# A change to a kernel

A Trainium2 kernel in raw Bass. Each change is traced through the code before it is run; then its result is given, and at the end why.

## The inputs

From the reference program:

~~~python
kernel_name = 'mk_early_fusion_d2_tok_img768_r4_ed4753'
~~~

The reference program's inputs, by name, type and shape:

~~~text
x: float32 [2, 32, 128, 128]
txt: float32 [2, 32, 192]
L0_tok_conv_w: float32 [128, 32, 8, 8]
L0_tok_conv_b: float32 [128]
L0_tok_ln1_g: float32 [2, 128]
L0_tok_ln1_b: float32 [2, 128]
L0_tok_qkv_w: float32 [2, 128, 1536]
L0_tok_out_w: float32 [2, 512, 128]
L0_tok_out_b: float32 [2, 128]
L0_tok_ln2_g: float32 [2, 128]
L0_tok_ln2_b: float32 [2, 128]
L0_tok_ff1_w: float32 [2, 128, 512]
L0_tok_ff1_b: float32 [2, 512]
L0_tok_ff2_w: float32 [2, 512, 128]
L0_tok_ff2_b: float32 [2, 128]
L0_tok_lnf_g: float32 [128]
L0_tok_lnf_b: float32 [128]
L0_tok_head_w: float32 [128, 192]
L0_tok_head_b: float32 [192]
L0_attn_w_qkv: float32 [576, 192]
L0_attn_w_proj: float32 [192, 192]
L0_attn_b_proj: float32 [192]
L0_ffn_norm_w: float32 [192]
L0_ffn_router_w: float32 [8, 192]
L0_ffn_gate_w: float32 [8, 384, 192]
L0_ffn_up_w: float32 [8, 384, 192]
L0_ffn_down_w: float32 [8, 192, 384]
L1_attn_ln1_g: float32 [8, 192]
L1_attn_ln1_b: float32 [8, 192]
L1_attn_qw: float32 [8, 12, 16, 16]
L1_attn_qb: float32 [8, 12, 16]
L1_attn_kw: float32 [8, 12, 16, 16]
L1_attn_kb: float32 [8, 12, 16]
L1_attn_vw: float32 [8, 12, 16, 16]
L1_attn_vb: float32 [8, 12, 16]
L1_attn_ln2_g: float32 [8, 192]
L1_attn_ln2_b: float32 [8, 192]
L1_attn_w1: float32 [8, 768, 192]
L1_attn_b1: float32 [8, 768]
L1_attn_w2: float32 [8, 192, 768]
L1_attn_b2: float32 [8, 192]
L1_ffn_gate_weight: float32 [8, 192]
L1_ffn_w1: float32 [8, 192, 768]
L1_ffn_b1: float32 [8, 768]
L1_ffn_w2: float32 [8, 768, 192]
L1_ffn_b2: float32 [8, 192]
~~~

## The kernel

This version passes the check below. Parts that the changes do not touch are left out, as marked.

~~~python
from contextlib import ExitStack
import numpy as np
import concourse.bass as bass
from concourse import mybir
F32 = mybir.dt.float32
F32R = mybir.dt.float32r
I32 = mybir.dt.int32
ALU = mybir.AluOpType
ACT = mybir.ActivationFunctionType
AX = mybir.AxisListType
B = 2
D = 192
CH = (128, 64)
TILE = 96
NT = 3
TILES = B * NT
TOK = NT * TILE
IMG = 256
DT, T_LAYERS, T_HEADS, T_DH, T_FF = 128, 2, 8, 64, 512
# ... lines 20 to 26 left out
HEADS, DH = 12, 16
E1, F1, F1C = 8, 384, 3
LAYERS, MLP, MLPC = 8, 768, 6
HALF = D // 2
# ... lines 31 to 48 left out
def build(nc, a, out):
# ... lines 50 to 54 left out
    with ctx:
# ... lines 56 to 61 left out
        rank8 = sb("rank8", [TILE, 1, E1])
# ... lines 63 to 68 left out
        H = sb("H", [TILE, TILES, D])
# ... lines 70 to 82 left out
        normed = sem("normed")
# ... lines 84 to 87 left out
        NORM_A = 2 * T_LAYERS + 1
        NORM_M = NORM_A + 1
        NORM_R = NORM_M + 2
        NORM_E = NORM_R + 1
        TURN_A = NORM_A
# ... lines 93 to 101 left out
            def step(ins):
                n[0] += 1
                ins.then_inc(signal, 1)
                dve.wait_ge(signal, base + n[0])
            return step, n
        def norm_stats(dve, step, src, rows, norm, rms=False):
# ... lines 108 to 114 left out
            if rms:
                step(last)
                step(nc.vector.tensor_tensor(veps[:, :], mv[:, :, 0], mv[:, :, 0], ALU.mult))
                step(nc.vector.tensor_tensor(mv[:, :, 1], mv[:, :, 1], veps[:, :], ALU.add))
                last = nc.vector.memset(mv[:, :, 0], 0.0)
            last.then_inc(var_ready, 1)
        def norm_rstd(pool, norm, eps, n_step):
            pool.wait_ge(var_ready, norm + 1)
            nc.gpsimd.tensor_tensor(veps[:, :], mv[:, :, 1], eps[:, :], ALU.add).then_inc(pool_step, 1)
            pool.wait_ge(pool_step, n_step + 1)
            nc.gpsimd.tensor_tensor(rstd[:, :], veps[:, :], minus_half[:, :], ALU.pow).then_inc(rstd_ready, 1)
        def norm_apply(dve, src, dst, rows, norm):
            dve.wait_ge(rstd_ready, norm + 1)
            for i in range(TILES):
                r = rows[i % NT]
                nc.vector.tensor_scalar(dst(i), src(i), mv[0:r, i, 0:1], rstd[0:r, i:i + 1],
                                        ALU.subtract, ALU.mult).then_inc(normed, 1)
# ... lines 132 to 142 left out
        def turned_out(dve, tokens, chunks, base, gain=None, shift=None, first=4):
            for b in range(B):
                for c in range(chunks):
# ... lines 146 to 148 left out
                    if gain is None:
                        ins = nc.vector.tensor_copy(xT[0:n, c, b, 0:tokens], src)
                    elif shift is None:
                        ins = nc.vector.tensor_scalar(xT[0:n, c, b, 0:tokens], src, gain(c), None, ALU.mult)
                    else:
                        ins = nc.vector.tensor_scalar(xT[0:n, c, b, 0:tokens], src, gain(c), shift(c),
                                                      ALU.mult, ALU.add)
# ... lines 156 to 160 left out
        router_w = sb("router_w", [128, 2, E1])
        gate_up_w = sb("gate_up_w", [128, 2, 2 * F1])
        down_w = sb("down_w", [128, F1C, D])
# ... lines 164 to 167 left out
        l_qkv_w = sb("l_qkv_w", [128, 2, 3 * HALF])
# ... lines 169 to 230 left out
        def tokenizer_sync(sp):
# ... lines 232 to 241 left out
            for b in range(B):
                sp.dma_start(H[T_ROWS[2]:TILE, b * NT + 2, :], a["txt"][b]).then_inc(txt_in, 16)
        def tokenizer_tensor(pe):
# ... lines 245 to 258 left out
            for l in range(T_LAYERS):
                turn(pe, xn, T_ROWS, 1, normed, 2 * l * TILES)
# ... lines 261 to 333 left out
                turn(pe, xn, T_ROWS, 1, normed, (2 * l + 1) * TILES)
# ... lines 335 to 350 left out
            turn(pe, xn, T_ROWS, 1, normed, 2 * T_LAYERS * TILES)
# ... lines 352 to 396 left out
        def tokenizer_vector(dve):
            def step(ins):
                linked(dve, ins)
# ... lines 400 to 407 left out
            for l in range(T_LAYERS):
# ... lines 409 to 424 left out
                for i in range(TILES):
# ... lines 426 to 428 left out
                    step(nc.vector.tensor_reduce(tq_max[0:r, i, :], q, AX.X, ALU.add))
                    step(nc.vector.reciprocal(tq_sum[0:r, i, :], tq_max[0:r, i, :]))
                    nc.vector.tensor_tensor(q, q, tq_sum[0:r, i, :].unsqueeze(2).to_broadcast([r, T_HEADS, T_DH]),
                                            ALU.mult).then_inc(tq_norm, 1)
                dve.wait_ge(tk_exp, (l + 1) * B * IC)
                step(nc.vector.reciprocal(tk_rec[:, :, :], tk_sum[:, :, :]))
                for b in range(B):
                    for c in range(IC):
                        dve.wait_ge(tctx_done, (l * B + b) * IC + c + 1)
                        nc.vector.scalar_tensor_tensor(tctx[:, b, c, :], bank[:, c, 0:128], tk_rec[:, c, b:b + 1],
                                                       head64[:, :], ALU.mult, ALU.mult).then_inc(tctx_ready, 1)
                rb = l * 2 * DT
                for i in range(TILES):
                    r = T_ROWS[i % NT]
                    last = nc.vector.tensor_tensor(tok_tile(X, i), tok_tile(X, i), t_rows[0:r, rb:rb + DT], ALU.add)
                step(last)
                for i in range(TILES):
                    r = T_ROWS[i % NT]
                    dve.wait_ge(tproj_done, l * TILES + i + 1)
                    last = nc.vector.tensor_tensor(tok_tile(X, i), tok_tile(X, i), bank[0:r, i % 4, 0:DT], ALU.add)
# ... lines 449 to 454 left out
                for i in range(TILES):
                    r = T_ROWS[i % NT]
                    last = nc.vector.tensor_tensor(tok_tile(X, i), tok_tile(X, i), t_rows[0:r, rb + DT:rb + 2 * DT], ALU.add)
                step(last)
                for i in range(TILES):
                    r = T_ROWS[i % NT]
                    dve.wait_ge(tff2_done, l * TILES + i + 1)
                    nc.vector.tensor_tensor(tok_tile(X, i), tok_tile(X, i), bank[0:r, 6 + i % 2, 0:DT],
                                            ALU.add).then_inc(x_ready, 1)
# ... lines 464 to 468 left out
            for i in range(TILES):
                r = T_ROWS[i % NT]
                dve.wait_ge(tff2_done, T_TILES + i + 1)
                nc.vector.tensor_tensor(H[0:r, i, :], bank[0:r, i % 4, 0:D], t_rows[0:r, T_LAYERS * 2 * DT:], ALU.add).then_inc(x_ready, 1)
# ... lines 473 to 489 left out
        down_parts = lb("down_parts", [128, 2, F1C, D], F32R)
        m_in = lb("m_in", [TILE, TILES, D])
        m_prob = lb("m_prob", [TILE, E1, TILES])
        m_work = lb("m_work", [TILE, TILES, E1])
        m_pick = lb("m_pick", [TILE, TILES, E1])
        m_rest = lb("m_rest", [TILE, TILES, E1])
        m_p = lb("m_p", [TILE, TILES, E1])
# ... lines 497 to 507 left out
        pT = rb("pT", [128, 2, TOK])
        pT_parts = rb("pT_parts", [128, 2, 2, TOK], F32R)
        qk_w_parts = rb("qk_w_parts", [128, 2, 2, 2 * HALF], F32R)
        qk_parts = rb("qk_parts", [HALF, 2, 4, TOK], F32R)
        qk_stack = rb("qk_stack", [128, B, HEADS, 2, TOK], F32R)
        minus_max = rb("minus_max", [TILE, NT, HEADS], F32R)
        shift_rows = rb("shift_rows", [HEADS // 2, 2, TOK], F32R)
        probs = rb("probs", [128, 4, 2, TOK])
        v_ext = rb("v_ext", [128, TILES, HEADS, 32])
# ... lines 517 to 519 left out
        o_tmp = rb("o_tmp", [TILE, NT, 4, DH])
# ... lines 521 to 536 left out
        def attn_tensor(pe):
            turn(pe, xn, full, 2, normed, NORM_A * TILES)
# ... lines 539 to 596 left out
        def attn_vector(dve):
            def step(ins):
                linked(dve, ins)
            dve.wait_ge(txt_in, 16 * B)
            dve.wait_ge(x_ready, T_TILES + TILES)
            norm_stats(dve, step, lambda i: H[:, i, :], full, NORM_A)
            norm_apply(dve, lambda i: H[:, i, :], lambda i: xn[:, i, :], full, NORM_A)
            turned_out(dve, TOK, 2, turn_base(TURN_A, 0))
            dve.wait_ge(a_in, 80)
            step(nc.vector.tensor_tensor(H[:, :, :], H[:, :, :], a_row[:, :].unsqueeze(1).to_broadcast([TILE, TILES, D]), ALU.add))
            for i in range(TILES):
                dve.wait_ge(tv_copied, T_TILES + i + 1)
                nc.vector.scalar_tensor_tensor(a_kabs[:, i, :], a_kv[:, i, 0:D], -1.0, a_kv[:, i, 0:D],
                                               ALU.mult, ALU.max).then_inc(a_kabs_ready, 1)
            for m in range(2):
                n = CH[m]
                dve.wait_ge(a_qT_ready, m + 1)
                nc.vector.tensor_reduce(a_qsum[0:n, m, :], a_qT[0:n, m, :, :], AX.X, ALU.add, apply_absolute_value=True)
            for b in range(B):
                for m in range(2):
# ... lines 617 to 622 left out
                    step(nc.vector.tensor_tensor(a_rec[0:n, b, m:m + 1], a_ksum[0:n, b, m:m + 1],
                                                 a_qsum[0:n, m, b:b + 1], ALU.mult))
                    nc.vector.scalar_tensor_tensor(a_ctx[0:n, b, m, 0:n], bank[0:n, m, 0:n], a_rec[0:n, b, m:m + 1],
                                                   head16[0:n, 0:n], ALU.mult, ALU.mult).then_inc(tctx_ready, 1)
            for i in range(TILES):
                dve.wait_ge(tproj_done, T_TILES + i + 1)
                nc.vector.tensor_tensor(H[:, i, :], H[:, i, :], bank[0:TILE, i % 4, 0:D], ALU.add).then_inc(x_attn, 1)
# ... lines 630 to 648 left out
        MIDS = [(m, slice(0, B)) for m in range(F1C - 1)] + [(F1C - 1, slice(b, b + 1)) for b in range(B)]
# ... lines 650 to 660 left out
        def mix_sync_loop(sp):
            with sp.Fori(0, E1 - 1) as e:
# ... lines 663 to 666 left out
        def turn_twice(pe, norm):
            for b in range(B):
                for c in range(2):
                    for j in range(NT):
                        i = b * NT + j
                        if c == 0:
                            pe.wait_ge(normed, norm * TILES + i + 1)
# ... lines 674 to 698 left out
        def mix_tensor(pe):
# ... lines 700 to 702 left out
            for i in range(TILES):
                b, j = divmod(i, NT)
                last = two_chunks(bank[0:TILE, 6, i * E1:(i + 1) * E1], lambda c: xT[:, c, b, j * TILE:(j + 1) * TILE],
# ... lines 706 to 708 left out
            with pe.Fori(0, E1) as e:
                pe.wait_ge(w_lo, 2 * e + 1)
                for m in range(F1C):
                    for up, signal in ((0, gate_done), (1, up_done)):
                        u = 2 * m + up
                        if u == 3 or u == 5:
                            pe.wait_ge(silu_done, e * F1C + (u - 3) // 2 + 1)
# ... lines 716 to 722 left out
                for i in range(TILES):
# ... lines 724 to 727 left out
                    for c in range(F1C):
                        if j == 0 and c == (F1C - 1 if b == 0 else 0):
                            pe.wait_ge(mid_lo, e * len(MIDS) + F1C + b)
                        elif i == 0 and c == 0:
                            pe.wait_ge(mid_lo, e * len(MIDS) + F1C - 1)
                        for x, w in ((0, 0), (0, 1), (1, 0)):
                            last = nc.tensor.matmul(bank[0:TILE, 6 + i % 2, 0:D], hid_parts[:, x * F1C + c, b, tokens],
                                                    down_parts[:, w, c, :], start=(c == 0 and x + w == 0),
                                                    stop=(c == F1C - 1 and x == 1))
                    last.then_inc(down_done, 1)
        def mix_scalar(act):
# ... lines 739 to 749 left out
            def run(e, last):
                for m in range(F1C):
                    if m >= 1:
                        high(e, m - 1)
                    act.wait_ge(gate_done, e * F1C + m + 1)
                    if m >= 2:
                        act.wait_ge(mid_lo, e * len(MIDS) + m - 1)
                    nc.scalar.activation(siluT[:, m % 2, :, :], bank[:, 2 * (2 * m % 3):2 * (2 * m % 3) + 2, 0:TOK],
                                         ACT.Silu).then_inc(silu_done, 1)
                for k in range(F1C - 1, len(MIDS)):
                    high(e, k)
                if not last:
                    act.wait_ge(up_done, e * F1C + F1C)
                    weights_high(e + 1, False)
                    act.wait_ge(down_done, e * TILES + TILES)
                    weights_high(e + 1, True)
            weights_high(0, False)
            weights_high(0, True)
            input_high(act, 1)
            act.wait_ge(exp8_in, 1)
            nc.scalar.activation(m_work[:, :, :], m_work[:, :, :], ACT.Exp).then_inc(exp8_done, 1)
            with act.Fori(0, E1 - 1) as e:
                run(e, False)
            run(E1 - 1, True)
        def mix_pool(pool):
            norm_rstd(pool, NORM_M, eps5, NORM_M)
            norm_rstd(pool, NORM_M + 1, eps6, NORM_M + 1)
        def softmax8(dve, step, logits, mixture, shape):
            step(nc.vector.tensor_reduce(m_one[:, :], logits, AX.X, ALU.max))
            nc.vector.tensor_tensor(m_work[:, :, :], logits, m_one[:, :].unsqueeze(2).to_broadcast(shape),
                                    ALU.subtract).then_inc(exp8_in, 1)
            dve.wait_ge(exp8_done, mixture)
            step(nc.vector.tensor_reduce(m_one[:, :], m_work[:, :, :], AX.X, ALU.add))
            step(nc.vector.reciprocal(m_two[:, :], m_one[:, :]))
            step(nc.vector.tensor_tensor(m_p[:, :, :], m_work[:, :, :], m_two[:, :].unsqueeze(2).to_broadcast(shape), ALU.mult))
        def mix_vector(dve):
            def step(ins):
                linked(dve, ins)
            shape = [TILE, TILES, E1]
            def weights_low(e, down, quarter=None):
                raw, parts = (down_w, down_parts) if down else (gate_up_w, gate_up_parts)
                if down or quarter == 0:
                    dve.wait_ge(w_hi, 2 * e + 1 + down)
                c, n = (slice(0, F1C), slice(0, D)) if down else (quarter // 2, slice(quarter % 2 * F1, (quarter % 2 + 1) * F1))
                last = nc.vector.tensor_tensor(parts[:, 1, c, n], raw[:, c, n], parts[:, 0, c, n].bitcast(F32), ALU.subtract)
                if down or quarter == 3:
                    last.then_inc(w_lo, 1)
            def low(e, k):
                m, b = MIDS[k]
# ... lines 799 to 806 stand in the diff
                    nc.vector.tensor_tensor(siluT[:, m % 2, b, :], siluT[:, m % 2, b, :], bank[:, s + b.start:s + b.stop, 0:TOK],
                                            ALU.mult).then_inc(mid_ready, 1)
                    if m < F1C - 1:
                        low(e, k)
                for k in range(F1C - 1, len(MIDS)):
                    low(e, k)
                for i in range(TILES):
                    dve.wait_ge(down_done, e * TILES + i + 1)
                    nc.vector.scalar_tensor_tensor(H[:, i, :], bank[0:TILE, 6 + i % 2, 0:D],
                                                   m_prob[:, bass.ds(e, 1), i:i + 1].rearrange("p e i -> p (e i)")
                                                   if not last else m_prob[:, e, i:i + 1], H[:, i, :],
                                                   ALU.mult, ALU.add).then_inc(m_added, 1)
                    if i < 4 and not last:
                        weights_low(e + 1, False, i)
# ... lines 821 to 829 stand in the diff
                    dve.wait_ge(turned, turn_base(TURN_A, 1) + 2 * b + c + 1)
# ... lines 831 to 840 stand in the diff
            def best(src, dst):
                step(nc.vector.tensor_reduce(m_one[:, :], src[:, :, :], AX.X, ALU.max))
                step(nc.vector.tensor_tensor(m_work[:, :, :], src[:, :, :], m_one[:, :].unsqueeze(2).to_broadcast(shape),
                                             ALU.is_equal))
                step(nc.vector.tensor_tensor(m_work[:, :, :], m_work[:, :, :], rank, ALU.mult))
# ... lines 846 to 857 stand in the diff
        def pair(name):
            return [sem(f"{name}{b}") for b in range(B)]
        l_qkv_in = sem("l_qkv_in")
        l_pvec_in = sem("l_pvec_in")
        l_mvec_in = sem("l_mvec_in")
        w1_in = sem("w1_in")
        w2_in = sem("w2_in")
        presets = sem("presets")
        layer_link = sem("layer_link")
        l_var = pair("l_var")
        l_eps = pair("l_eps")
        l_rstd = pair("l_rstd")
        l_normed = pair("l_normed")
        l_turned = pair("l_turned")
        p_high = pair("p_high")
        p_ready = pair("p_ready")
        P_HIGH, P_READY, P_WEIGHTS = (3, 2), (5, 4), (1, 0)
        xT_up = pair("xT_up")
        qk_done = pair("qk_done")
        hi_ready = pair("hi_ready")
        lo_ready = pair("lo_ready")
        q_cleared = pair("q_cleared")
        stacked = pair("stacked")
        v_done = pair("v_done")
        v_ready = pair("v_ready")
        row_scores = pair("row_scores")
        row_taken = pair("row_taken")
        shift_turned = pair("shift_turned")
        shift_copied = pair("shift_copied")
        shift_in = [[sem(f"shift_in{b}{c}") for c in range(2)] for b in range(B)]
        scores_done = pair("scores_done")
# ... lines 889 to 954 left out
        def half(s, b, n, mlp_of, project_of):
            o = 1 - b
            for u in range(ROWS):
# ... lines 958 to 960 left out
                if mlp_of is not None:
# ... lines 962 to 975 left out
            if mlp_of is not None:
                for k in range(ROWS - DOWN_AT, DOWNS):
                    s.down(o, mlp_of, k)
            if project_of is not None:
                s.norm(o, project_of, 0)
            s.scores(b, n, 0)
            for k in range(STEPS):
# ... lines 983 to 987 left out
                if project_of is not None:
# ... lines 989 to 1005 left out
                if project_of is not None and k == QUERY_AT - 2:
# ... lines 1007 to 1030 left out
        def load_qkv(sp, n):
            sp.dma_start(l_qkv_w[0:HALF, :, :].rearrange("p c n -> p (c n)"), one("qkv", n)).then_inc(l_qkv_in, 16)
# ... lines 1033 to 1044 left out
        def layers_sync_loop(sp):
            class Sync(Steps):
                def stack(self, b, n, c):
# ... lines 1048 to 1051 left out
                    for part, pick in enumerate(picks):
                        heads = slice(c * HEADS // 2, (c + 1) * HEADS // 2)
                        sp.dma_start(qk_stack[DH * part:DH * (part + 1), b, heads, :, :].bitcast(F32),
                                     qk_parts[:, c, pick, :].bitcast(F32)).then_inc(stacked[b], 16)
                def shift(self, b, n, c):
                    sp.wait_ge(shift_copied[b], 2 * n + c + 1)
                    sp.dma_start(qk_stack[SHIFT_ROW:SHIFT_ROW + 1, b, c * HEADS // 2:(c + 1) * HEADS // 2, 0, :].bitcast(F32),
# ... lines 1059 to 1074 left out
            with sp.Fori(0, LAYERS - 1) as n:
# ... lines 1076 to 1083 left out
            with sp.Fori(0, E2 - 1) as e:
                sp.wait_ge(w_lo, e * 2 + 2 * E1 + 1)
                load_w1(sp, e + LAYERS + 1)
                sp.dma_start(w1[64:128, 1, :], one("w1_b", e + LAYERS + 1)).then_inc(w1_in, 16)
                sp.wait_ge(w_lo, e * 2 + 2 * E1 + 2)
                load_w2(sp, e + LAYERS + 1)
        def layers_tensor(pe):
            class Tensor(Steps):
                def turn(self, b, n, second):
                    chunks = CH if second else (HALF, HALF)
# ... lines 1094 to 1101 left out
                def query(self, b, n, u):
# ... lines 1103 to 1107 left out
                    for w, x in ((0, 0), (0, 1), (1, 0)):
                        last = nc.tensor.matmul(bank[0:HALF, SIDE + which, 0:TOK],
                                                qk_w_parts[:, w, c, which * HALF:(which + 1) * HALF], pT_parts[:, x, c, :],
                                                start=(w + x == 0), stop=(w == 1))
                    last.then_inc(qk_done[b], 1)
                def values(self, b, n, j):
# ... lines 1114 to 1117 left out
                    for c in range(2):
                        last = nc.tensor.matmul(bank[0:TILE, SIDE + j % 2, c * HALF:(c + 1) * HALF],
                                                pT[:, c, j * TILE:(j + 1) * TILE], l_qkv_w[:, c, 2 * HALF:3 * HALF],
                                                start=True, stop=True)
                    last.then_inc(v_done[b], 1)
                def row(self, b, n, u):
# ... lines 1124 to 1128 left out
                    for r in range(2):
                        last = nc.tensor.matmul(bank[0:TILE, 2 * (u % 2) + r, 0:TOK],
                                                qk_stack[:, b, 2 * g + r, 0, j * TILE:(j + 1) * TILE],
                                                qk_stack[:, b, 2 * g + r, 1, :],
# ... lines 1133 to 1142 left out
                def scores(self, b, n, k):
                    quad, t = divmod(k, NT)
                    for h in range(2):
# ... lines 1146 to 1153 left out
                        for r in range(2):
                            last = nc.tensor.matmul(bank[0:TILE, 2 * (u % 2) + r, 0:TOK],
                                                    qk_stack[:, b, 2 * g + r, 1, t * TILE:(t + 1) * TILE],
                                                    qk_stack[:, b, 2 * g + r, 0, :],
                                                    start=True, stop=True)
                        last.then_inc(scores_done[b], 1)
                def weigh(self, b, n, k):
# ... lines 1161 to 1166 left out
                    for r in range(4):
                        last = nc.tensor.matmul(bank[32 * r:32 * r + 32, 4 + quad % 2, 0:TOK], v_ext[:, b * NT + t, 4 * quad + r, :],
                                                probs[:, (2 * k + r // 2) % 4, r % 2, :], start=(t == 0), stop=(t == NT - 1))
# ... lines 1170 to 1197 left out
            pe.wait_ge(presets, 4)
            begin(s)
            with pe.Fori(0, LAYERS - 1) as n:
                body(s, n)
            end(s)
        def layers_scalar(act):
            class Scalar(Steps):
# ... lines 1205 to 1212 left out
                def weight_parts(self, n):
                    act.wait_ge(l_qkv_in, n * 16 + 16)
                    nc.scalar.activation(qk_w_parts[:, 0, :, :], l_qkv_w[:, :, 0:2 * HALF], ACT.Copy).then_inc(p_high[0], 1)
                def input_parts(self, b, n):
                    for c in range(2):
                        act.wait_ge(p_ready[b], P_READY[b] * n + P_WEIGHTS[b] + c + 1)
                        nc.scalar.activation(pT_parts[0:HALF, 0, c, :], pT[0:HALF, c, :], ACT.Copy).then_inc(p_high[b], 1)
                def split(self, b, n, u):
                    c, which = divmod(u, 2)
                    act.wait_ge(qk_done[b], n * QK_UNITS + u + 1)
                    nc.scalar.activation(qk_parts[:, c, 2 * which, :], bank[0:HALF, SIDE + which, 0:TOK], ACT.Identity,
                                         bias=p_cols[0:HALF, P_BQ + u:P_BQ + u + 1]).then_inc(hi_ready[b], 1)
                def shift(self, b, n, c):
                    act.wait_ge(shift_turned[b], 2 * n + c + 1)
                    nc.scalar.activation(shift_rows[:, c, :], bank[0:HEADS // 2, 5, 0:TOK], ACT.Copy).then_inc(shift_copied[b], 1)
                def exps(self, b, n, k):
                    for u in (2 * k, 2 * k + 1):
                        act.wait_ge(scores_done[b], n * UNITS + u + 1)
                        if u >= 4:
                            act.wait_ge(pv_done[b], n * STEPS + (u - 4) // 2 + 1)
                        nc.scalar.activation(probs[0:TILE, u % 4, :, :], bank[0:TILE, 2 * (u % 2):2 * (u % 2) + 2, 0:TOK], ACT.Exp,
                                             scale=float(DH) ** -0.5).then_inc(probs_ready[b], 1)
                def up(self, b, n, m):
                    if m == 0:
                        act.wait_ge(l_mvec_in, n * 32 + 32)
                    act.wait_ge(up_done1[b], n * MLPC + m + 1)
                    nc.scalar.activation(hidT[:, m, :], bank[:, SIDE + m % 2, 0:TOK], ACT.Gelu,
                                         bias=m_cols[:, M_B1 + m:M_B1 + m + 1]).then_inc(gelu_ready[b], 1)
            s = Scalar()
            act.wait_ge(presets, 4)
            begin(s)
# ... lines 1244 to 1249 stand in the diff
                    t = slice(b * NT, (b + 1) * NT)
                    k = 2 * n + second + 1
                    pool.wait_ge(l_var[b], k)
                    nc.gpsimd.tensor_tensor(veps[:, t], mv[:, t, 1], eps5[:, t], ALU.add).then_inc(l_eps[b], 1)
                    pool.wait_ge(l_eps[b], k)
                    nc.gpsimd.tensor_tensor(rstd[:, t], veps[:, t], minus_half[:, t], ALU.pow).then_inc(l_rstd[b], 1)
                def turn(self, b, n, second):
                    if second:
                        pool.wait_ge(l_mvec_in, n * 32 + 32)
                        pool.wait_ge(l_normed[b], 2 * NT * n + 2 * NT)
                        t = R[:, b * NT:(b + 1) * NT, :]
                        nc.gpsimd.tensor_tensor(t, t, m_row[:, :].unsqueeze(1).to_broadcast([TILE, NT, D]),
                                                ALU.add).then_inc(r_biased[b], 1)
                def query(self, b, n, u):
                    if u == 0:
# ... lines 1265 to 1284 stand in the diff
            with pool.Fori(0, LAYERS - 1) as n:
                body(s, n)
            end(s)
        def layers_vector(dve):
            class Vector(Steps):
                def norm(self, b, n, second):
                    for i in range(b * NT, (b + 1) * NT):
                        last = nc.vector.bn_stats(stats[:, i, :], R[:, i, :])
                    self.step(last)
                    nc.vector.memset(carrier[:, :], 0.0)
                    for i in range(b * NT, (b + 1) * NT):
                        last = nc.vector.bn_aggr(mv[:, i, :], stats[:, i, :])
                    last.then_inc(l_var[b], 1)
                def apply(self, b, n, second):
                    dve.wait_ge(l_rstd[b], 2 * n + second + 1)
                    for i in range(b * NT, (b + 1) * NT):
                        nc.vector.tensor_scalar(xn[:, i, :], R[:, i, :], mv[:, i, 0:1], rstd[:, i:i + 1],
                                                ALU.subtract, ALU.mult).then_inc(l_normed[b], 1)
                def turn(self, b, n, second):
                    if not second:
                        dve.wait_ge(l_pvec_in, n * 32 + 32)
                        for c in range(2):
                            dve.wait_ge(l_turned[b], 4 * n + c + 1)
                            nc.vector.tensor_scalar(pT[0:HALF, c, :], bank[0:HALF, SIDE + c, 0:TOK], p_cols[0:HALF, c:c + 1],
                                                    p_cols[0:HALF, 2 + c:3 + c], ALU.mult, ALU.add).then_inc(p_ready[b], 1)
                def weight_parts(self, n):
                    dve.wait_ge(p_high[0], P_HIGH[0] * n + 1)
                    nc.vector.tensor_tensor(qk_w_parts[:, 1, :, :], l_qkv_w[:, :, 0:2 * HALF],
                                            qk_w_parts[:, 0, :, :].bitcast(F32), ALU.subtract).then_inc(p_ready[0], 1)
                def input_parts(self, b, n):
                    for c in range(2):
                        dve.wait_ge(p_high[b], P_HIGH[b] * n + P_WEIGHTS[b] + c + 1)
                        nc.vector.tensor_tensor(pT_parts[0:HALF, 1, c, :], pT[0:HALF, c, :],
                                                pT_parts[0:HALF, 0, c, :].bitcast(F32), ALU.subtract).then_inc(p_ready[b], 1)
                def split(self, b, n, u):
# ... lines 1320 to 1322 left out
                    nc.vector.scalar_tensor_tensor(qk_parts[:, c, lo, :], bank[0:HALF, SIDE + which, 0:TOK],
                                                   p_cols[0:HALF, P_BQ + u:P_BQ + u + 1], qk_parts[:, c, hi, :].bitcast(F32),
                                                   ALU.add, ALU.subtract).then_inc(lo_ready[b], 1)
                def values(self, b, n, j):
                    dve.wait_ge(v_done[b], n * NT + j + 1)
                    nc.vector.tensor_tensor(v_ext[0:TILE, b * NT + j, :, 0:DH],
                                            bank[0:TILE, SIDE + j % 2, 0:D].rearrange("p (h d) -> p h d", d=DH),
                                            p_row[:, :].rearrange("p (h d) -> p h d", d=DH), ALU.add).then_inc(v_ready[b], 1)
# ... lines 1331 to 1338 left out
                def merge(self, b, n, o):
                    dve.wait_ge(o_turned[b], n * QUADS + o + 1)
                    src = bank[0:TILE, 4 + o % 2, 0:NT * 128].rearrange("p (j h d) -> p j h d", j=NT, d=32)
                    self.step(nc.vector.reciprocal(o_rec[:, :, :], src[:, :, :, DH]))
                    self.step(nc.vector.tensor_tensor(o_tmp[:, :, :, :], src[:, :, :, 0:DH],
                                                      o_rec[:, :, :].unsqueeze(3).to_broadcast([TILE, NT, 4, DH]), ALU.mult))
                    dst = R[:, b * NT:(b + 1) * NT, o * 64:(o + 1) * 64].rearrange("p j (h d) -> p j h d", d=DH)
                    nc.vector.tensor_tensor(dst, dst, o_tmp[:, :, :, :], ALU.add).then_inc(o_added[b], 1)
                    if o == QUADS - 1:
                        dve.wait_ge(o_added[b], n * QUADS + QUADS)
                def down(self, b, n, k):
# ... lines 1350 to 1355 left out
                    nc.vector.tensor_tensor(R[:, b * NT + j, :], R[:, b * NT + j, :], bank[0:TILE, SIDE + j % 2, 0:D],
                                            ALU.add).then_inc(r_ready[b], 1)
                    if j == NT - 1:
                        dve.wait_ge(r_ready[b], n * NT + NT)
            def step(ins):
                linked(dve, ins)
# ... lines 1362 to 1364 left out
            norm_stats(dve, step, lambda i: H[:, i, :], full, NORM_R)
            norm_apply(dve, lambda i: H[:, i, :], lambda i: R[:, i, :], full, NORM_R)
            dve.wait_ge(normed, (NORM_R + 1) * TILES)
            begin(s)
            with dve.Fori(0, LAYERS - 1) as n:
# ... lines 1370 to 1374 left out
            nc.vector.tensor_tensor(H[:, :, :], H[:, :, :], R[:, :, :], ALU.add).then_inc(h_layers, 1)
# ... lines 1376 to 1410 left out
        W_BASE = 2 * E1
# ... lines 1412 to 1420 left out
        def mix2_store(sp):
            for b in range(B):
                sp.wait_ge(y_added, E2 * TILES + (b + 1) * NT)
                sp.dma_start(out[b].rearrange("(j p) d -> p j d", p=TILE), H[:, b * NT:(b + 1) * NT, :]).then_inc(stored, 16)
            sp.wait_ge(stored, 16 * B)
        def mix2_tensor(pe):
# ... lines 1427 to 1452 left out
            with pe.Fori(0, E2) as e:
# ... lines 1454 to 1463 left out
                for i in range(TILES):
                    b, j = divmod(i, NT)
                    tokens = slice(j * TILE, (j + 1) * TILE)
                    for c in range(H2C):
# ... lines 1468 to 1473 left out
                        for x, w in ((hid_parts, 0), (hid_parts, 1), (hid2_low, 0)):
                            last = nc.tensor.matmul(bank[0:TILE, TILE_BANKS[i], 0:D], x[:, c, b, tokens], down2_parts[:, w, c, :],
                                                    start=(c == 0 and x is hid_parts and w == 0),
                                                    stop=(c == H2C - 1 and x is hid2_low))
                    last.then_inc(down2_done, 1)
        def mix2_scalar(act):
# ... lines 1480 to 1492 left out
            def run(e, last):
                nc.scalar.activation(act_carrier[:, :], eps5[0:1, 0:1], ACT.Gelu_apprx_tanh)
                act.wait_ge(down2_done, e * TILES + TILES)
                weights_high(e, True)
                for m in range(H2C):
                    if m >= 1:
                        high(e, m - 1)
                    act.wait_ge(up2_done, e * H2C + m + 1)
                    if m >= RING2:
                        act.wait_ge(hid2_lo, e * len(HIDS) + m - RING2 + 1)
                    bias = b1_cols[:, e, m:m + 1] if last else b1_cols[:, bass.ds(e, 1), m:m + 1].rearrange("p e m -> p (e m)")
                    for b in (slice(0, B),) if m < H2C - 1 else (slice(0, 1), slice(1, B)):
                        nc.scalar.activation(mid2[:, m % RING2, b, :], bank[:, 2 * (m % 4) + b.start:2 * (m % 4) + b.stop, 0:TOK],
                                             ACT.Gelu_apprx_tanh, bias=bias).then_inc(act2_ready, 1)
                for k in range(H2C - 1, len(HIDS)):
                    high(e, k)
                if not last:
                    weights_high(e + 1, False)
# ... lines 1511 to 1516 left out
            with act.Fori(0, E2 - 1) as e:
                run(e, False)
            run(E2 - 1, True)
        def mix2_pool(pool):
            norm_rstd(pool, NORM_E, eps5, NORM_E)
        def mix2_vector(dve):
            def step(ins):
                linked(dve, ins)
            shape = [TILE, TILES, E2]
            def weights_low(e, down, quarter=None):
                raw, parts = (w2, down2_parts) if down else (w1, up2_parts)
                if down or quarter == 0:
                    dve.wait_ge(w_hi, e * 2 + W_BASE + 1 + down)
                half = H2 // 2
                c, n = (slice(0, H2C), slice(0, D)) if down else (quarter // 2, slice(quarter % 2 * half, (quarter % 2 + 1) * half))
                last = nc.vector.tensor_tensor(parts[:, 1, c, n], raw[:, c, n], parts[:, 0, c, n].bitcast(F32), ALU.subtract)
                if down or quarter == 3:
                    last.then_inc(w_lo, 1)
            def add(e, i, gate):
                dve.wait_ge(down2_done, e * TILES + i + 1)
                nc.vector.scalar_tensor_tensor(H[:, i, :], bank[0:TILE, TILE_BANKS[i], 0:D], gate, H[:, i, :],
                                               ALU.mult, ALU.add).then_inc(y_added, 1)
            def run(e, last):
                own, _ = loop_linker(dve, layer_link, e * len(VECTOR_HIGH) + LINKS * (LAYERS - 1))
                weights_low(e, True)
                highs = 0
                for k, (m, b) in enumerate(HIDS):
                    if m in VECTOR_HIGH:
                        dve.wait_ge(act2_ready, e * len(HIDS) + k + 1)
                        own(nc.vector.tensor_copy(hid_parts[:, m, b, :], mid2[:, m % RING2, b, :]))
                    else:
                        highs += 1
                        dve.wait_ge(hid2_hi, e * (len(HIDS) - len(VECTOR_HIGH)) + highs)
                    nc.vector.tensor_tensor(hid2_low[:, m, b, :], mid2[:, m % RING2, b, :], hid_parts[:, m, b, :].bitcast(F32),
                                            ALU.subtract).then_inc(hid2_lo, 1)
                for i in range(TILES):
                    gate = s_gate[:, e, i:i + 1] if last else s_gate[:, bass.ds(e, 1), i:i + 1].rearrange("p e i -> p (e i)")
                    add(e + 1, i, gate)
                    if i < 4 and not last:
                        weights_low(e + 1, False, i)
            norm_stats(dve, step, lambda i: H[:, i, :], full, NORM_E)
            norm_apply(dve, lambda i: H[:, i, :], lambda i: xn[:, i, :], full, NORM_E)
# ... lines 1559 to 1562 left out
            for quarter in range(4):
                weights_low(0, False, quarter)
# ... lines 1565 to 1567 left out
            step(nc.vector.tensor_copy(s_score[:, :, :].rearrange("p e i -> p i e"), m_p[:, :, :]))
# ... lines 1569 to 1575 left out
            for t in range(DIGITS):
# ... lines 1577 to 1580 left out
                nc.vector.tensor_reduce(s_count[:, :], s_reach[:, :, :], AX.X, ALU.add).then_inc(tries_counted, 1)
                dve.wait_ge(tries_total, t + 1)
                step(nc.vector.scalar_tensor_tensor(s_ok[:, :], bank[0:TILE, 1, 0:TRIES], float(PICKED), s_try[:, :],
                                                    ALU.is_ge, ALU.mult))
                step(nc.vector.tensor_reduce(s_least[:, :], s_ok[:, :], AX.X, ALU.max))
            nc.vector.tensor_scalar(above, score, s_least[:, 0:1], None, ALU.is_gt, ALU.add,
# ... lines 1587 to 1589 left out
            step(nc.vector.tensor_scalar(s_ok[:, 0:1], bank[0:TILE, 1, 0:1], -1.0, float(PICKED), ALU.mult, ALU.add))
# ... lines 1591 to 1593 left out
            step(nc.vector.tensor_tensor_scan(rank, gate, s_zero[:, :], 0.0, ALU.add, ALU.add))
            step(nc.vector.tensor_tensor(rank, rank, gate, ALU.subtract))
            step(nc.vector.tensor_tensor(rank, rank, bank[0:TILE, 2, 0:E2 * TILES], ALU.add))
            step(nc.vector.scalar_tensor_tensor(rank, rank, s_ok[:, 0:1], markf, ALU.is_lt, ALU.mult))
            step(nc.vector.tensor_tensor(rank, rank, above, ALU.add))
            nc.vector.tensor_tensor(gate, rank, score, ALU.mult).then_inc(gate_ready, 1)
            dve.wait_ge(gate_turned, 1)
            nc.vector.tensor_copy(s_gateT[:, :, :], bank[0:E2, 0:2, 0:TOK]).then_inc(gateT_ready, 1)
            for i in range(TILES):
                add(0, i, ones[0:TILE, 0:1])
            with dve.Fori(0, E2 - 1) as e:
                run(e, False)
            run(E2 - 1, True)
# ... lines 1607 to 1620 left out
        @block.gpsimd
        def _(pool):
            for w in (a_w, router_w, w1, gate2_w):
                nc.gpsimd.memset(w[64:128, 1, :], 0.0)
            nc.gpsimd.memset(xT[64:128, 1, :, :], 0.0).then_inc(pool_const, 1)
            pool.wait_ge(pool_const, 1)
            nc.gpsimd.memset(minus_half[:, :], -0.5)
            nc.gpsimd.memset(eps5[:, :], 1e-5)
            nc.gpsimd.memset(eps6[:, :], 1e-6)
            nc.gpsimd.memset(ident[:, :], 0.0)
            nc.gpsimd.memset(ones[:, :], 1.0)
            nc.gpsimd.memset(lower[:, :], 1.0)
            nc.gpsimd.memset(head64[:, :], float(T_DH) ** -0.5)
            nc.gpsimd.memset(head16[:, :], 1.0).then_inc(pool_const, 1)
            pool.wait_ge(pool_const, 2)
            nc.gpsimd.affine_select(out=ident[:, :], in_=ident[:, :], compare_op=ALU.not_equal, fill=1.0, base=0,
                                    pattern=[[-1, 128]], channel_multiplier=1)
            nc.gpsimd.affine_select(out=lower[:, :], in_=lower[:, :], compare_op=ALU.is_gt, fill=0.0, base=0,
                                    pattern=[[1, TILE]], channel_multiplier=-1).then_inc(pool_const, 1)
            n = 3
            for mask, width in ((head64, T_DH), (head16, DH)):
                view = mask[:, :].rearrange("p (h d) -> p h d", d=width)
                nc.gpsimd.affine_select(out=view, in_=view, compare_op=ALU.is_ge, fill=0.0, base=0,
                                        pattern=[[-width, 128 // width], [0, width]], channel_multiplier=1).then_inc(pool_const, 1)
                n += 1
                pool.wait_ge(pool_const, n)
                nc.gpsimd.affine_select(out=view, in_=view, compare_op=ALU.is_ge, fill=0.0, base=width - 1,
                                        pattern=[[width, 128 // width], [0, width]], channel_multiplier=-1).then_inc(pool_const, 1)
                n += 1
                pool.wait_ge(pool_const, n)
            nc.gpsimd.iota(rank8[:, 0, :], pattern=[[-1, E1]], base=E1, channel_multiplier=0,
# ... lines 1652 to 1657 stand in the diff
        @block.tensor
        def _(pe):
            tokenizer_tensor(pe)
            attn_tensor(pe)
            mix_tensor(pe)
            layers_tensor(pe)
            mix2_tensor(pe)
        @block.scalar
        def _(act):
            tokenizer_scalar(act)
            attn_scalar(act)
            mix_scalar(act)
            layers_scalar(act)
            mix2_scalar(act)
        @block.vector
        def _(dve):
            dve.wait_ge(cols_in, 16)
            dve.wait_ge(masks_ready, 1)
            tokenizer_vector(dve)
            attn_vector(dve)
            mix_vector(dve)
            layers_vector(dve)
            mix2_vector(dve)
def layout(x):
    f = lambda n: np.asarray(x[n])
    rows = lambda m, n=128: np.ascontiguousarray(m.reshape(-1, n, m.shape[-1]).transpose(1, 0, 2))
    col = lambda v: np.pad(v.reshape(-1, 1), ((0, 128 - v.size), (0, 0)))
    cut = lambda v: [col(v[k:k + 128]) for k in range(0, v.size, 128)]
    p = {}
    im = f("x").reshape(B, 32, 16, 8, 16, 8).transpose(1, 3, 5, 0, 2, 4).reshape(PATCH_K, B * IMG)
    p["patches"] = rows(im)
# ... lines 1689 to 1711 left out
    p["down"] = f("L0_ffn_down_w").transpose(0, 2, 1).reshape(E1, F1C, 128, D).transpose(0, 2, 1, 3)
    blocks = np.zeros((LAYERS, HALF, 2, 3, HALF), np.float32)
    for h in range(HEADS):
        c, g = divmod(h, GROUPS)
        for which, n in enumerate("qkv"):
            to = slice(DH * g, DH * (g + 1)) if n == "v" else slice(g, None, GROUPS)
            blocks[:, DH * g:DH * (g + 1), c, which, to] = f(f"L1_attn_{n}w")[:, h].transpose(0, 2, 1)
    p["qkv"] = blocks.reshape(LAYERS, HALF, -1)
    half = lambda v: [col(v[k:k + HALF]) for k in range(0, v.size, HALF)]
# ... lines 1721 to 1745 left out
~~~

## The check

Each version is built for the chip and then run in the instruction-level simulator with its race detector on. The run must end, and the outputs must be finite and agree with the reference within bounds. A version can fail by a data race, a semaphore race, a deadlock, NaN or inf, wrong values, a read of memory that it has not written, or a refusal by the build. The simulator fills memory that was never written with NaN and refuses most reads of bytes that still belong to an earlier tile.

## Change 1, to the kernel above

~~~diff
--- before.py
+++ after.py
@@ -799,8 +799,10 @@
                 dve.wait_ge(mid_hi, e * len(MIDS) + k + 1)
                 nc.vector.tensor_tensor(hid_parts[:, F1C + m, b, :], siluT[:, m % 2, b, :], hid_parts[:, m, b, :].bitcast(F32),
                                         ALU.subtract).then_inc(mid_lo, 1)
-            def run(e, last):
+            def run(e, last, between=None):
                 for k, (m, b) in enumerate(MIDS):
+                    if k == F1C - 1 and between is not None:
+                        between()
                     dve.wait_ge(silu_done, e * F1C + m + 1)
                     dve.wait_ge(up_done, e * F1C + m + 1)
                     s = 2 * ((2 * m + 1) % 3)
@@ -821,9 +823,14 @@
                 if not last:
                     weights_low(e + 1, True)
             norm_stats(dve, step, lambda i: H[:, i, :], full, NORM_M)
+            for quarter in range(2):
+                weights_low(0, False, quarter)
             norm_apply(dve, lambda i: H[:, i, :], lambda i: m_in[:, i, :], full, NORM_M)
             dve.wait_ge(normed, (NORM_M + 1) * TILES)
             norm_stats(dve, step, lambda i: m_in[:, i, :], full, NORM_M + 1, rms=True)
+            for quarter in range(2, 4):
+                weights_low(0, False, quarter)
+            weights_low(0, True)
             norm_apply(dve, lambda i: m_in[:, i, :], lambda i: xn[:, i, :], full, NORM_M + 1)
             for b in range(B):
                 for c in range(2):
@@ -831,10 +838,6 @@
                     nc.vector.tensor_scalar(xT[:, c, b, :], bank[:, 4 + 2 * b + c, 0:TOK], cols[:, C_NORMW + c:C_NORMW + c + 1],
                                             None, ALU.mult).then_inc(xT_ready, 1)
             input_low(dve, 0)
-            for quarter in range(4):
-                weights_low(0, False, quarter)
-            weights_low(0, True)
-            step(nc.vector.tensor_tensor(H[:, :, :], H[:, :, :], m_in[:, :, :], ALU.add))
             dve.wait_ge(router_done, 1)
             softmax8(dve, step, bank[0:TILE, 6, 0:TILES * E1].rearrange("p (i e) -> p i e", e=E1), 1, shape)
             rank = rank8[:, :, :].to_broadcast(shape)
@@ -846,12 +849,15 @@
                 step(nc.vector.tensor_reduce(m_one[:, :], m_work[:, :, :], AX.X, ALU.max))
                 step(nc.vector.tensor_tensor(dst[:, :, :], m_work[:, :, :], m_one[:, :].unsqueeze(2).to_broadcast(shape),
                                              ALU.is_equal))
-            best(m_p, m_pick)
-            step(nc.vector.scalar_tensor_tensor(m_rest[:, :, :], m_pick[:, :, :], -2.0, m_p[:, :, :], ALU.mult, ALU.add))
-            best(m_rest, m_rest)
-            step(nc.vector.tensor_tensor(m_pick[:, :, :], m_pick[:, :, :], m_rest[:, :, :], ALU.add))
-            step(nc.vector.tensor_tensor(m_prob[:, :, :].rearrange("p e i -> p i e"), m_p[:, :, :], m_pick[:, :, :], ALU.mult))
-            with dve.Fori(0, E1 - 1) as e:
+            def pick():
+                best(m_p, m_pick)
+                step(nc.vector.scalar_tensor_tensor(m_rest[:, :, :], m_pick[:, :, :], -2.0, m_p[:, :, :], ALU.mult, ALU.add))
+                best(m_rest, m_rest)
+                step(nc.vector.tensor_tensor(m_pick[:, :, :], m_pick[:, :, :], m_rest[:, :, :], ALU.add))
+                nc.vector.tensor_tensor(H[:, :, :], H[:, :, :], m_in[:, :, :], ALU.add)
+                step(nc.vector.tensor_tensor(m_prob[:, :, :].rearrange("p e i -> p i e"), m_p[:, :, :], m_pick[:, :, :], ALU.mult))
+            run(0, False, pick)
+            with dve.Fori(1, E1 - 1) as e:
                 run(e, False)
             run(E1 - 1, True)
             dve.wait_ge(m_added, E1 * TILES)
@@ -1244,6 +1250,18 @@
             with act.Fori(0, LAYERS - 1) as n:
                 body(s, n)
             end(s)
+        def layers_pool_presets(pool):
+            pool.wait_ge(normed, (NORM_A + 1) * TILES)
+            nc.gpsimd.memset(qk_stack[:, :, :, 0, :].bitcast(F32), 0.0).then_inc(presets, 1)
+            nc.gpsimd.memset(qk_stack[:, :, :, 1, :].bitcast(F32), 1.0).then_inc(presets, 1)
+            nc.gpsimd.memset(v_ext[:, :, :, DH + 1:32], 0.0)
+            nc.gpsimd.memset(v_ext[:, :, :, DH:DH + 1], 1.0).then_inc(presets, 1)
+            pool.wait_ge(presets, 3)
+            nc.gpsimd.memset(l_qkv_w[HALF:128, :, :], 0.0)
+            nc.gpsimd.memset(pT[HALF:128, :, :], 0.0)
+            nc.gpsimd.memset(pT_parts[HALF:128, :, :, :].bitcast(F32), 0.0)
+            nc.gpsimd.memset(probs[TILE:128, :, :, :], 0.0)
+            nc.gpsimd.memset(v_ext[TILE:128, :, :, :], 0.0).then_inc(presets, 1)
         def layers_pool(pool):
             class Pool(Steps):
                 def norm(self, b, n, second):
@@ -1265,20 +1283,6 @@
                         pool.wait_ge(l_turned[b], 4 * n + 2)
                         nc.gpsimd.tensor_tensor(pool_carrier[:, :], eps5[0:1, 0:1], eps5[0:1, 0:1], ALU.add)
                         nc.gpsimd.memset(qk_stack[32:STACK, b, :, 0, :].bitcast(F32), 0.0).then_inc(q_cleared[b], 1)
-            nc.gpsimd.memset(v_ext[:, :, :, DH + 1:32], 0.0)
-            nc.gpsimd.memset(v_ext[:, :, :, DH:DH + 1], 1.0)
-            nc.gpsimd.memset(qk_stack[:, :, :, 0, :].bitcast(F32), 0.0).then_inc(presets, 1)
-            pool.wait_ge(presets, 1)
-            nc.gpsimd.memset(qk_stack[32:64, :, :, 1, :].bitcast(F32), 1.0).then_inc(presets, 1)
-            pool.wait_ge(presets, 2)
-            nc.gpsimd.memset(qk_stack[64:128, :, :, 1, :].bitcast(F32), 0.0).then_inc(presets, 1)
-            pool.wait_ge(presets, 3)
-            nc.gpsimd.memset(l_qkv_w[HALF:128, :, :], 0.0)
-            nc.gpsimd.memset(pT[HALF:128, :, :], 0.0)
-            nc.gpsimd.memset(pT_parts[HALF:128, :, :, :].bitcast(F32), 0.0)
-            nc.gpsimd.memset(probs[TILE:128, :, :, :], 0.0)
-            nc.gpsimd.memset(v_ext[TILE:128, :, :, :], 0.0).then_inc(presets, 1)
-            pool.wait_ge(presets, 4)
             norm_rstd(pool, NORM_R, eps5, NORM_R)
             s = Pool()
             begin(s)
@@ -1652,6 +1656,7 @@
                            allow_small_or_imprecise_dtypes=True).then_inc(masks_ready, 1)
             tokenizer_pool(pool)
             norm_rstd(pool, NORM_A, eps5, NORM_A)
+            layers_pool_presets(pool)
             mix_pool(pool)
             layers_pool(pool)
             mix2_pool(pool)
~~~

### Trace

Step 1. Hunks in order.
- `run` gains `between`, called at `k == F1C - 1`.
- The expert-0 `weights_low` calls move to just after two `norm_stats` calls: `gate_up_parts`, `down_parts`, `w_hi`, `w_lo`.
- They leave their old place after `input_low`, and so does the stepped `H += m_in`.
- The top-2 choice becomes `pick()`, holding the `H` add unstepped. `run(0, False, pick)` is peeled and the loop becomes `Fori(1, E1 - 1)`.
- `layers_pool_presets` is new: `qk_stack`, `v_ext`, `l_qkv_w`, `pT`, `pT_parts`, `probs`, semaphore `presets`.
- The old memsets and their waits on `presets` 1, 2, 3 and 4 go from `layers_pool`.
- The Pool block calls the presets between NORM_A and `mix_pool`.

Step 2. Peeled loop counts. With E1 = 8 the old loop ran e = 0..6 and then 7. The new order is 0, then 1..6, then 7. For e = 0 the waits include `silu_done` and `up_done` 1, 2, 3, 3, `mid_hi` 1..4 and `down_done` 1..6. PE and Act keep `Fori(0, ...)` with the same thresholds. `m_prob[:, bass.ds(e, 1), i:i + 1]` with e = 0 is a size-1 slice, so the rearrange to [96, 1] has its three dims. `weights_low(1, ...)` waits `w_hi` 3 and 4, as before.

Step 3. Can pausing at k = 2 deadlock? MIDS has four entries: m = 0, m = 1, and m = 2 split by b. Vector performs low 0 and low 1 before `pick`. Low 1 needs `mid_hi` 2. Act issues `high(e, 1)` at the top of m = 2, before its gate wait and before `mid_lo` 1, and it needs only Vector's mid result. `pick` itself waits on nothing but Vector's own link semaphore. No cycle appears.

Step 4. PSUM during `pick`. PE may start the down matmul of tile 0 into bank 6 at `mid_lo` 2, which now comes before `pick`. Router logits also sit in bank 6. Is anything in `pick` still reading them? `best` reads `m_p`, `m_rest`, `m_work`, `m_one` and `rank8`. Both logit reads are in `softmax8`, which precedes run 0, and `dve.wait_ge(exp8_done, mixture)` follows them. The bank is free. `softmax8` is also past its Act exchange, so Act no longer touches `m_work`.

Step 5. Same-engine dependencies in `pick`. The Trainium skill's Vector page says that a same-engine read-after-write needs a semaphore or comparable separation. The `H` add has no increment of its own, but the `m_prob` instruction after it is stepped, and Vector is strict FIFO. This is the `last`/`step(last)` pattern. The first tile update of `H` comes after that step and after `down_done`. `m_prob` reads `m_pick`, written by a stepped instruction with only the independent `H` add in between. The input `m_in` is covered by `normed >= (NORM_M + 1) * TILES`. `m_in` must survive until then: the printed mix code writes it only in the first `norm_apply`.

Step 6. Is `H` needed earlier with `m_in` added? `norm_stats(NORM_M)` and the first apply read the old `H`, as before. The next reader is the expert accumulation. The deferral changes no value.

Step 7. Early weight splits. Quarter 0 waits `w_hi` 1, quarters 1..3 rely on it, and down waits `w_hi` 2. `w_lo` still goes 1 for gate/up (quarter 3) and 2 for down. Act calls `weights_high(0, False)` and `weights_high(0, True)` before `input_high(act, 1)`, so no printed Act wait on the normalised inputs stands in front. The body of `weights_high` is left out. Vector has sent all six `x_attn` increments and `var_ready` for NORM_M before its first new wait. A cycle would need an Act wait on a later norm, and none is printed. For the down split Pool can already produce the NORM_M+1 rstd.

Step 8. Could `gate_up_parts[:, 1]` or `down_parts[:, 1]` overlay attention data still live? Vector waited `tproj_done` for all six tiles before these writes, which puts PE's attention matmuls behind it. The buffers live across norm M include `H`, `stats`, `mv`, `m_in` and `xn`. `m_in` and `down_parts` are both `lb` allocations and live together later. Addresses are left out.

Step 9. Does the split disturb `mv` or `rstd`? It touches neither; `norm_apply` still waits `rstd_ready`, which Pool raises after `var_ready`. The RMS path ends with the zero memset carrying `var_ready`, ahead of the splits.

Step 10. Presets values. Old slot 1 rows 64..127 were 0 and rows 32..63 were 1; now all 128 rows are 1. The contraction multiplies slot 1 by slot 0. Slot 0 is cleared on all rows, then the DMAs write rows `DH * part` upward and SHIFT_ROW. Rows never written give 0 × 1 = 0, both in `row` and in `scores`. The shift row was 1 inside 32..63 and still is, assuming it lies there. Rows 0..31 of slot 1 hold 1 until the stack DMAs overwrite them. Finite and equal.

Step 11. Presets ordering. Increments: slot 0 gives 1, slot 1 gives 2, the `v_ext` ones column gives 3, the last `v_ext` memset gives 4. The wait for 3 precedes the overlapping `v_ext[TILE:128]` zeroing. The unsignalled `v_ext[..., DH + 1:32]` memset precedes the signalled one, and a core serves the same partitions in both. Value 3 covers both `qk_stack` memsets, so the later clear of rows 32..STACK is ordered. The removed wait for 4 guarded Pool only; its later code touches `qk_stack`, `R`, `veps` and `rstd`, not the four last padding buffers. PE and Act keep `presets >= 4`. The full-partition memsets start at 0, the others at 96: SBUF, legal for Pool.

Step 12. Are the preset bytes free at the earlier time? `normed >= (NORM_A + 1) * TILES` follows Vector's `x_ready` wait and the final `tff2_done` waits, so tokenizer PE work is over. The `rb` buffers used to be preset after NORM_M+1 rstd, already during the mix, so mix buffers beside them are unaffected. The new window is attention: `a_kv`, `a_qT`, `a_kabs`, `a_ctx`. Their allocations are left out; an overlay with `rb` would be a race, but no printed line shows one. Pool has no attention work in its block behind the presets, so the first thing the memsets delay is the NORM_M rstd.

Step 13. Weighing. Semaphore totals, loop trips and bank 6 check out. The riskiest new access is the early write of the large `rb` buffers; the line that covers it against the tokenizer is `pool.wait_ge(normed, (NORM_A + 1) * TILES)`, with the attention overlay left unseen. The likely alternative failure would be a data race there. The forecast is that the version passes.

Verdict before the run: it passes the check (chance of passing: 80 in 100).

### Result

The version passed the check. It also gave the right result on a Trainium2 chip.

## Why change 1 passed

A near version failed with a data race:

~~~text
RaceCondition: Serialization hazard (Pool instruction with Q7 core 6 writing SBUF partitions 96-111 then Pool instruction with Q7 core 0 writing SBUF partitions 96-111): the earlier instruction is Pool instruction #41 and engine Pool is only synchronized with Pool instructions through #37 when the current instruction issues; two Q7 cores both reading, or both writing, the same 16 SBUF partitions at the same time can corrupt data and hang the Pool engine (seen on trn2 hardware). Make the Pool engine wait for the earlier instruction's completion before it issues the current one.
Earlier instruction:
[cut]
~~~

From that version to this one:

~~~diff
--- before.py
+++ after.py
@@ -1256,10 +1256,10 @@
             nc.gpsimd.memset(qk_stack[:, :, :, 1, :].bitcast(F32), 1.0).then_inc(presets, 1)
             nc.gpsimd.memset(v_ext[:, :, :, DH + 1:32], 0.0)
-            nc.gpsimd.memset(v_ext[:, :, :, DH:DH + 1], 1.0)
+            nc.gpsimd.memset(v_ext[:, :, :, DH:DH + 1], 1.0).then_inc(presets, 1)
+            pool.wait_ge(presets, 3)
             nc.gpsimd.memset(l_qkv_w[HALF:128, :, :], 0.0)
             nc.gpsimd.memset(pT[HALF:128, :, :], 0.0)
             nc.gpsimd.memset(pT_parts[HALF:128, :, :, :].bitcast(F32), 0.0)
-            nc.gpsimd.memset(probs[TILE:128, :, :, :], 0.0).then_inc(presets, 1)
-            pool.wait_ge(presets, 3)
+            nc.gpsimd.memset(probs[TILE:128, :, :, :], 0.0)
             nc.gpsimd.memset(v_ext[TILE:128, :, :, :], 0.0).then_inc(presets, 1)
         def layers_pool(pool):
~~~

The riskiest place is in `layers_pool_presets`, between two groups of Pool memsets. The first four start at partition 0, where core 6 has 96-111. The next five start at `HALF` or `TILE`, both 96, where core 0 has 96-111. The message states the deciding rule: two cores must not both write the same 16 partitions at once. It speaks of partitions and not of buffers, so different buffers do not help. The Trainium skill adds that consecutive Pool instructions are no barrier between cores.

Here `memset(v_ext[:, :, :, DH:DH + 1], 1.0).then_inc(presets, 1)` and `pool.wait_ge(presets, 3)` stand before `memset(l_qkv_w[HALF:128, :, :], 0.0)`. The unsignalled `DH + 1:32` memset is covered too, since each core does its share of it before the signalled one.

The near version waited for 3 only before `v_ext[TILE:128]`. That guarded the overlapping `v_ext` bytes but let four memsets starting at 96 follow the partition-0 ones unordered. Its message, core 6 then core 0 on 96-111, fits this. Earlier instruction #41 is likely one of the partition-0 memsets and the later one likely the `l_qkv_w` memset; neither is named.

The old code had waits on `presets` 1, 2 and 3 at each change of start partition. The dropped wait for 4 does no harm as far as the printed lines show: `qk_stack[32:STACK]` is cleared only after `l_turned`, which is presumably raised in PE's `turn` (its body is left out), after `pe.wait_ge(presets, 4)`. The `norm_rstd` work that comes sooner is presumably on partitions 0-95, below the padding memsets; the allocation of `veps` is left out.

The trace in hindsight. The forecast was right. Step 11 found the deciding wait but gave it a narrower purpose: it "precedes the overlapping `v_ext[TILE:128]` zeroing". The near version kept that order and still failed, so the change of core map at partition 96 is the reason that was missed. Step 11 is also false in "the four last padding buffers": five are written after the wait, `l_qkv_w`, `pT`, `pT_parts`, `probs` and `v_ext`. Its list of what Pool touches later leaves out `pool_carrier`, and comparing buffers does not by itself clear the dropped wait, since the hazard goes by partitions. Steps 7, 8 and 12 rested on left-out bodies or allocations. The clean run with the race detector settles, for the simulator, the doubt over an overlay with attention buffers and the Act order in `weights_high`. The near version's fault was not raised as a suspicion.

To carry over. When Pool memsets are moved or their waits thinned out, compare the start partitions of neighbouring instructions: where the start changes and the partitions overlap, a completion wait or an explicit drain must stand between them, even if the buffers differ.
